# A change to a kernel

A Trainium2 kernel in raw Bass. Each change is traced through the code before it is run; then its result is given, and at the end why.

## The inputs

From the reference program:

~~~python
kernel_name = 'mk_macaron_d1_jaxref_r8_7745a9'
~~~

The reference program's inputs, by name, type and shape:

~~~text
L0_attn_x: float32 [8, 1024, 128]
L0_attn_Wq: float32 [128, 128]
L0_attn_bq: float32 [128]
L0_attn_Wk: float32 [128, 128]
L0_attn_bk: float32 [128]
L0_attn_Wv: float32 [128, 128]
L0_attn_bv: float32 [128]
L0_attn_Wo: float32 [128, 128]
L0_attn_bo: float32 [128]
L0_ffn_wqkv: float32 [2, 128, 1536]
L0_ffn_q_scale: float32 [2, 64]
L0_ffn_k_scale: float32 [2, 64]
L0_ffn_wo: float32 [2, 512, 128]
L0_ffn_ln_g: float32 [2, 128]
L0_ffn_ln_b: float32 [2, 128]
L0_ffn_w1: float32 [2, 128, 682]
L0_ffn_b1: float32 [2, 682]
L0_ffn_w2: float32 [2, 341, 128]
L0_ffn_b2: float32 [2, 128]
~~~

## The kernel

This version passes the check below. Parts that the changes do not touch are left out, as marked.

~~~python
from contextlib import ExitStack
import numpy as np
import concourse.bass as bass
from concourse import mybir
F32 = mybir.dt.float32
BF16 = mybir.dt.bfloat16
ACT = mybir.ActivationFunctionType
ALU = mybir.AluOpType
AX_X = mybir.AxisListType.X
P = 128
HEADS, DH, WIN = 8, 64, 64
INNER = HEADS * DH
HALF = P // 2
DEPTH = 2
LAYERS = 2 * DEPTH
HID = int(P * 4 * 2 / 3)
HID_CHUNKS = [(c, min(P, HID - c)) for c in range(0, HID, P)]
GROUP = 4
# ... lines 19 to 25 stand in the diff
def rotary_tables(n):
    half = np.arange(0, DH, 2, dtype=np.float32)
    inv_freq = (1.0 / (10000.0 ** (half / DH).astype(np.float64))).astype(np.float32)
    t = np.arange(n, dtype=np.float32)
    freqs = (t[:, None] * inv_freq[None, :]).astype(np.float64)
    base = ((half + 0.4 * DH) / (1.4 * DH)).astype(np.float32)
# ... lines 32 to 38 stand in the diff
    return out.astype(np.float32)
def window_masks():
    i = np.arange(P)[:, None] % WIN
# ... lines 42 to 47 left out
        self.L, self.row, self.n, self.m = L, row, n, m
class Group:
    def __init__(self, L, row, n, pairs, i):
        self.L, self.row, self.n, self.pairs, self.i = L, row, n, pairs, i
# ... lines 52 to 54 left out
def wait(engine, semaphore, value):
    if value > 0:
        engine.wait_ge(semaphore, value)
def before(t, k, times=1):
    return times * (t.n + 1 - k)
def macaron(nc, x_in, wq_in, bq_in, wk_in, bk_in, wv_in, bv_in, wo_att_in, bo_in,
            wqkv_in, qs_in, ks_in, wo_in, lng_in, lnb_in, w1_in, b1_in, w2_in, b2_in,
            rot_in, mask_in, id_in, out):
    B, N, D = x_in.shape
    MT = N // P
    NT = B * MT
    NG = NT // GROUP
# ... lines 67 to 71 left out
    with ExitStack() as ctx:
        sb = lambda n, s, dt=F32: ctx.enter_context(nc.sbuf_tensor(n, s, dt))
        sem = lambda n: ctx.enter_context(nc.semaphore(n))
        X = sb("X", [P, NT, D])
        Y = sb("Y", [P, NT, D])
        ident = sb("ident", [P, P])
        neg_half = sb("neg_half", [P, 16])
        ones_row = sb("ones_row", [1, P])
        psum = ctx.enter_context(nc.psum_tensor("psum", [P, 8 * BANK], F32))
        def bank(i, lo=0, hi=BANK, rows=slice(0, P)):
            return psum[rows, i * BANK + lo:i * BANK + hi]
        wqkv = sb("wqkv", [P, 3 * INNER])
        wo = sb("wo", [P, INNER // P, P])
# ... lines 85 to 94 left out
        sin = sb("sin", [P, MT, 2, DH])
        mask = sb("mask", [P, 2, BANK], BF16)
        ident16 = sb("ident16", [P, P], BF16)
        windows16 = sb("windows16", [P, P], BF16)
# ... lines 99 to 114 stand in the diff
            sb(n, [P, MT]) for n in ("half_even", "half_diff", "half_diff_sq", "spread", "spread_eps"))
        mean, var_eps, rstd = (sb(n, [P, 2, MT]) for n in ("mean", "var_eps", "rstd"))
        hid2 = sb("hid2", [P, 2, GCOLS])
# ... lines 118 to 120 left out
        shared = sb("shared", [P, 10 * N])
        h = shared[:, 0:3 * N].rearrange("p (i m d) -> p i m d", i=3, m=MT)
# ... lines 123 to 135 stand in the diff
        xT = qk_cos[:]
# ... lines 137 to 155 left out
        (ident_in, consts_in, consts_done, wa_in, w1_in_sem, w2_in_sem, scales_in, b1_psum, tables_ready,
# ... lines 157 to 170 stand in the diff
         vo_ready, shift_ready, ones_done, g_scores, th_half_ready, th_full_ready, mix_ready, theta_ready,
         top_ready, bias_ready, g_probs_ready, pT_psum, pT_ready, out_psum, g_rsum_ready, g_o, x_ready) = map(
# ... lines 173 to 176 left out
        vprev_ready = [sem(f"vprev_ready{i}") for i in range(4)]
        h_in = [sem(f"h_in{i}") for i in range(3)]
        heads = lambda t: t.rearrange("p (h d) -> p h d", d=DH)
        def tile_at(L, row):
            return Tile(L, row, L * NT + row, row % MT) if 0 <= row < NT else None
        def group_at(L, row):
            return Group(L, row, L * NG + row, L * NP + row // 2, row % 2) if 0 <= row < NG else None
# ... lines 184 to 187 left out
        def fills(L, g):
            return over(L) and g - NG >= -4
# ... lines 190 to 212 left out
        def pair(L, g, c):
            k = 3 * (g - two_pairs_from(L)) + c
# ... lines 215 to 228 stand in the diff
                return None
# ... lines 230 to 234 left out
        def _(sp):
# ... lines 236 to 277 left out
            def load_global():
# ... lines 279 to 281 left out
                for i, t in enumerate((bq_in, bk_in, bv_in)):
                    sp.dma_start(bias[:, i:i + 1], t.rearrange("(p o) -> p o", o=1)).then_inc(w_in, 16)
                sp.dma_start(bo, bo_in.rearrange("(o p) -> o p", o=1)).then_inc(w_in, 16)
            def store(b):
# ... lines 286 to 292 stand in the diff
                    sp.dma_start(vprev[0:WIN, t.m % 4], lo).then_inc(vprev_ready[t.m % 4], 16)
# ... lines 294 to 319 left out
            sp.dma_start(mask32, mask_in.rearrange("t p c -> p t c")).then_inc(consts_in, 16)
# ... lines 321 to 327 stand in the diff
        @block.gpsimd
# ... lines 329 to 340 stand in the diff
                wait(pool, z_ready, 2 * GROUP * (pairs - 1))
                nc.gpsimd.tensor_tensor(rstd[:, pairs % 2, :], var_eps[:, pairs % 2, :], neg_half[:, 0:MT],
                                        ALU.pow).then_inc(rstd_ready, 1)
            def normalise(T, rows):
# ... lines 345 to 350 left out
                nc.gpsimd.tensor_tensor(ln_rstd[:, q:q + n], ln_rstd[:, q:q + n], neg_half[:, 0:n],
                                        ALU.pow).then_inc(ln_root, 1)
                pool.wait_ge(ln_root, len(units))
                for i, row in enumerate(rows):
                    nc.gpsimd.tensor_scalar(Y[:, row, :], X[:, row, :], ln_moments[:, q + i, 0:1],
# ... lines 356 to 364 stand in the diff
                    deviation(L, 0)
                if s == NT - 1:
                    deviation(L, 1)
            def halves(L, g):
# ... lines 369 to 388 left out
        @block.scalar
# ... lines 390 to 406 stand in the diff
                x = x_bank(t)
                nc.scalar.copy(hT[0:HALF, t.m * P:(t.m + 1) * P], bank(x, 0, P, slice(0, HALF))).then_inc(hT_ready, 1)
# ... lines 409 to 415 stand in the diff
                wait(act, v_psum, before(t, 0))
# ... lines 417 to 423 stand in the diff
                    act.wait_ge(probsT_psum, 2 * t.n + i + 1)
                    wait(act, pv_ready, before(t, 1))
                    nc.scalar.copy(probsT[:, cols], bank(6 + i)).then_inc(probsT_ready, 1)
            def rotated(t):
                wait(act, scores_ready, before(t, 2))
                if t.row == 0 and t.L == DEPTH:
                    act.wait_ge(out_psum, NT)
                act.wait_ge(qkT_psum, 2 * t.n + 1)
                src = bank(0).rearrange("p (c n) -> p c n", n=P)
                nc.scalar.copy(kT[:, (t.m + 1) % 4, :, 0:WIN], src[:, :, WIN:P]).then_inc(kT_ready, 1)
                nc.scalar.copy(kT[:, t.m % 4, :, WIN:KT], src).then_inc(kT_ready, 1)
                act.wait_ge(qkT_psum, 2 * t.n + 2)
                nc.scalar.copy(qT[:, t.m % 2].rearrange("p c n -> p (c n)"), bank(qT_bank(t))).then_inc(qT_ready, 1)
            def normal(t):
                act.wait_ge(zT_psum, t.n + 1)
                wait(act, ag_psum, 3 * t.n)
                nc.scalar.copy(zT, bank(7 if t.row else 0)).then_inc(zT_ready, 1)
            def gated(t, c):
                size = HID_CHUNKS[c][1]
                act.wait_ge(ag_psum, 3 * t.n + c + 1)
                wait(act, hid_ready, 3 * t.n + c - 2)
                if c == 0:
                    act.wait_ge(b1_ready, 2 * t.L + 2)
# ... lines 447 to 478 stand in the diff
                gated(t, 0)
                if new:
                    tokens(new)
# ... lines 482 to 485 left out
                if new:
                    squares(new, 1)
# ... lines 488 to 494 stand in the diff
                for kind, i in first_pieces(L, g):
# ... lines 496 to 511 left out
            def global_slot(k):
                if t := query_at(k - 1):
# ... lines 514 to 519 left out
                    nc.scalar.activation(g_probs[:, q, :], theta[:, q, :], ACT.Exp, bias=bias_top[:, q:q + 1],
                                         scale=0.1).then_inc(g_probs_ready, 1)
# ... lines 522 to 547 left out
        def _(dve):
# ... lines 549 to 565 left out
            def gate_biases(L):
# ... lines 567 to 570 left out
                last = HID_CHUNKS[-1][1]
# ... lines 572 to 586 left out
            def maxima(t):
                for i in range(2):
                    s = bank(3 + i).rearrange("p (h k) -> p h k", k=P)
                    wait(dve, scores_ready, before(t, 0))
                    wait(dve, probs_ready, before(t, 1, 2))
# ... lines 592 to 617 stand in the diff
                wait(dve, sum_ready, before(t, 2))
                wait(dve, qkr_ready, before(t, 2))
                if t.row == 0:
                    dve.wait_ge(tables_ready, 4 * t.L + 4)
                    if t.L == DEPTH:
                        dve.wait_ge(g_scores, NT)
                sin_part(t, 0)
                cos_part(t, 0)
            def keys(t):
                dve.wait_ge(sq_ready, 2 * t.n + 2)
                cos_part(t, 1)
                wait(dve, floor_ready, before(t, 1))
                nc.vector.tensor_reduce(ssq[:], sq[:].rearrange("p (h d) -> p h d", d=DH), AX_X,
# ... lines 631 to 638 stand in the diff
            def statistics(L, p):
                pairs = L * NP + p
                hp, q = h[:, pairs % 3], pairs % 2
                dve.wait_ge(h_in[pairs % 3], 48 * (pairs // 3 + 1))
                for m in range(MT):
                    nc.vector.bn_stats(stats[:, m, :], hp[:, m, :]).then_inc(stats_ready, 1)
                dve.wait_ge(stats_ready, MT * (pairs + 1))
# ... lines 646 to 666 left out
            def product(t, c):
                size = HID_CHUNKS[c][1]
                dve.wait_ge(gate_ready, 3 * t.n + c + 1)
                wait(dve, mlp_ready, t.n - 1)
                nc.vector.scalar_tensor_tensor(
                    out=hid[c][0:size, t.i, :], in0=bank(pair(t.L, t.row, c)[0][0], rows=slice(0, size)),
                    scalar=b1g[0:size, 0, c:c + 1], in1=gate[c][0:size, :],
                    op0=ALU.add, op1=ALU.mult).then_inc(hid_ready, 1)
# ... lines 675 to 697 left out
            def local_slot(L, s):
# ... lines 699 to 720 stand in the diff
                    keys(t)
# ... lines 722 to 734 left out
                if s == NT - 2:
                    centre(group_at(L, 1))
                if s == NT - 1:
# ... lines 738 to 745 stand in the diff
                if u := group_at(L, g + 1):
                    centre(u)
                if u := group_at(L, g - 2):
# ... lines 749 to 842 left out
            nc.vector.memset(neg_half[:], -0.5).then_inc(consts_done, 1)
            nc.vector.memset(ones_row[:], 1.0).then_inc(consts_done, 1)
# ... lines 845 to 851 stand in the diff
            dve.wait_ge(ident_in, 16)
            nc.vector.tensor_copy(ident16[:], ident[:]).then_inc(consts_done, 1)
# ... lines 854 to 860 left out
            residual(group_at(LAYERS - 1, NG - 2))
            residual(group_at(LAYERS - 1, NG - 1))
        @block.tensor
        def _(pe):
            def gate_offsets(L):
                pe.wait_ge(w1_in_sem, 16 * 9 * (L + 1))
                wait(pe, zT_ready, NG * L)
                if L == DEPTH:
                    pe.wait_ge(vo_ready, 3 * B)
                for half in range(2):
                    for c, (lo, size) in enumerate(HID_CHUNKS):
                        col = half * 3 + c
                        last = nc.tensor.matmul(bank(7, col, col + 1, slice(0, size)),
# ... lines 874 to 907 stand in the diff
                    last = nc.tensor.transpose(bank(7 if t.row else 0, k * P, (k + 1) * P), z[:, t.i, k, :], ident[:])
                last.then_inc(zT_psum, 1)
            def combine(t):
                if t.row == 0:
                    pe.wait_ge(w2_in_sem, 16 * 4 * (t.L + 1))
                pe.wait_ge(hid_ready, 3 * t.n + 3)
                if t.row:
                    pe.wait_ge(y_ready, t.n)
                for k in range(GROUP):
                    for c, (lo, size) in enumerate(HID_CHUNKS):
                        rows = size if c < NC - 1 else size + 1
                        last = nc.tensor.matmul(bank(6, k * P, (k + 1) * P),
                                                hid[c][0:rows, t.i, k * P:(k + 1) * P], w2[0:rows, c, :],
                                                start=(c == 0), stop=(c == NC - 1))
                last.then_inc(mlp_ready, 1)
# ... lines 923 to 929 stand in the diff
                    pe.wait_ge(pT_ready, 2 * NT)
                elif t.row == 0:
                    wait(pe, hid_ready, 3 * NG * t.L)
# ... lines 933 to 941 left out
                for hh in range(4):
                    for i in range(2):
# ... lines 944 to 948 left out
                        last = nc.tensor.matmul(bank(3 + i, hh * P, (hh + 1) * P, slice(WIN, P)), q[:, WIN:P],
                                                k[:, WIN:KT], start=False, stop=True, skip_group_check=True)
                last.then_inc(scores_ready, 1)
            def tokens_transpose(t):
                if t.L % DEPTH == 0:
# ... lines 954 to 963 stand in the diff
                    wait(pe, rot_ready, before(t, 1, 6))
                elif t.L == DEPTH:
                    pe.wait_ge(theta_ready, NT - 1)
# ... lines 967 to 997 stand in the diff
                    pe.wait_ge(wa_in, 32 * (t.L + 1))
                wait(pe, hT_ready, before(t, 0, 2))
                if i == 1:
# ... lines 1001 to 1008 stand in the diff
                    wait(pe, rot_ready, before(t, 1, 6))
                nc.tensor.matmul(bank(i), hT[:, t.m * P:(t.m + 1) * P], wqkv[:, i * INNER:(i + 1) * INNER],
# ... lines 1011 to 1018 stand in the diff
                nc.tensor.matmul(bank(v_bank(t)), hT[:, t.m * P:(t.m + 1) * P], wqkv[:, 2 * INNER:3 * INNER],
# ... lines 1020 to 1052 stand in the diff
                if u := tile_at(t.L, t.row + 2):
                    pe.wait_ge(rot_ready, 6 * u.n + 3)
# ... lines 1055 to 1061 stand in the diff
                last.then_inc(qkT_psum, 1)
# ... lines 1063 to 1072 stand in the diff
                last.then_inc(qkT_psum, 1)
            def local_slot(L, s):
                tile = lambda d: tile_at(L, s + d)
                if s < 0:
                    if t := tile(4):
# ... lines 1078 to 1135 stand in the diff
                t = group_at(L, g)
                new = tile_at(L + 1, g - NG + 4) if fills(L, g) else None
# ... lines 1138 to 1144 left out
                if new:
                    project_qk(new, 0)
                gates(t, 2)
                if new:
# ... lines 1149 to 1155 stand in the diff
                combine(group_at(L, g - 1))
                if fills(L, g) and (u := tile_at(L + 1, g - NG + 2)):
                    keys_transpose(u)
                    queries_transpose(u)
            def prepare(n, kind, i):
                par, b = n % 2, piece_bank(n)
                if kind == "w" and i == 0:
                    pe.wait_ge(w_in, 16 * 8)
                    pe.wait_ge(hid_ready, 3 * (NG * (DEPTH - 1) + two_pairs_from(DEPTH - 1)))
                    for j in range(3):
                        last = nc.tensor.transpose(bank(0, j * P, (j + 1) * P), w_att[:, j, :], ident[:])
# ... lines 1167 to 1176 left out
                elif kind == "x":
# ... lines 1178 to 1184 left out
                    for m in range(4 * i, 4 * i + 4):
                        last = nc.tensor.transpose(bank(b, (m % 4) * P, (m % 4 + 1) * P), Y[:, MT * n + m, :], ident[:])
# ... lines 1187 to 1271 left out
~~~

## The check

Each version is built for the chip and then run in the instruction-level simulator with its race detector on. The run must end, and the outputs must be finite and agree with the reference within bounds. A version can fail by a data race, a semaphore race, a deadlock, NaN or inf, wrong values, a read of memory that it has not written, or a refusal by the build. The simulator fills memory that was never written with NaN and refuses most reads of bytes that still belong to an earlier tile.

## Change 1, to the kernel above

~~~diff
--- before.py
+++ after.py
@@ -19,7 +19,7 @@
 GCOLS = GROUP * P
 QK_SCALE = 8.0
 MASKED = -1e30
-HD1 = DH + 1
+NORM_SCALE = 256.0
 BANK = 512
 KT = WIN + P
 VU = P + 3
@@ -32,7 +32,7 @@
     power = (t - n // 2) / float(WIN // 2)
     scale = base[None, :].astype(np.float64) ** power[:, None].astype(np.float64)
     cos, sin = np.cos(freqs), np.sin(freqs)
-    q, k = QK_SCALE * scale, 1.0 / scale
+    q, k = NORM_SCALE * QK_SCALE * scale, NORM_SCALE / scale
     pair = lambda a, b: np.concatenate([a, b], axis=-1)
     out = np.stack([pair(cos * q, cos * q), pair(cos * k, cos * k),
                     pair(-sin * q, sin * q), pair(-sin * k, sin * k)])
@@ -99,16 +99,21 @@
         hT = sb("hT", [P, MT * P + 1])
         sq = sb("sq", [P, 2 * INNER])
         ssq = sb("ssq", [P, 16])
-        ssq_floor = sb("ssq_floor", [P, 16])
-        rnorm = sb("rnorm", [P, 16])
+        ssq_floor = sb("ssq_floor", [P, 2, 16])
+        least = sb("least", [P, 16])
+        log_ssq = sb("log_ssq", [P, 16])
+        rough = sb("rough", [P, 2, 16])
+        step = sb("step", [P, 3, 16])
+        rnorm = sb("rnorm", [P, 2, 16])
         qk_cos = sb("qk_cos", [P, 2, 2 * INNER])
         qk_sin = sb("qk_sin", [P, 2, 2 * INNER])
         qkr = sb("qkr", [P, 2 * INNER])
         qT = sb("qT", [P, 2, 4, P])
         kT = sb("kT", [P, 4, 4, KT])
-        v = sb("v", [P, 4, HEADS, HD1])
-        vprev = sb("vprev", [P, 4, HEADS, HD1])
+        v = sb("v", [P, 4, HEADS, DH])
+        vprev = sb("vprev", [P, 4, HEADS, DH])
         neg_max = sb("neg_max", [P, HEADS])
+        total_probs = sb("total_probs", [P, HEADS])
         rsum = sb("rsum", [P, HEADS])
         stats = sb("stats", [P, MT, 6])
         half_even, half_diff, half_diff_sq, spread, spread_eps = (
@@ -123,13 +128,12 @@
         z = shared[:, 3 * N:4 * N].rearrange("p (i k d) -> p i k d", i=2, k=GROUP)
         zT = shared[:, 4 * N:4 * N + GCOLS]
         gate2 = shared[:, 4 * N + GCOLS:5 * N]
-        o = shared[:, 5 * N:5 * N + INNER]
         oT = shared[:, 5 * N + INNER:6 * N]
         probsT = shared[:, 6 * N:7 * N]
-        probs = shared[:, 7 * N:8 * N]
+        probs = [shared[:, 7 * N:8 * N], shared[:, 9 * N:10 * N]]
         hid01 = shared[:, 8 * N:10 * N].rearrange("p (i c n) -> p i c n", i=2, c=2)
-        mask32 = probs.rearrange("p (t c) -> p t c", t=2)
-        gate = [probs[:, 0:GCOLS], probs[:, GCOLS:2 * GCOLS], gate2]
+        mask32 = probs[0].rearrange("p (t c) -> p t c", t=2)
+        gate = [probs[0][:, 0:GCOLS], probs[0][:, GCOLS:2 * GCOLS], gate2]
         hid = [hid01[:, :, 0, :], hid01[:, :, 1, :], hid2[:]]
         two = lambda lo: shared[:, lo * N:(lo + 2) * N].rearrange("p (i n) -> p i n", i=2)
         th_half, th_full, theta, g_probs, g_probsT = (two(2 * i) for i in range(5))
@@ -157,14 +161,14 @@
          w1g_ready, b1_ready, staged_T, hT_ready, qk_psum, v_psum, sq_ready, v_ready, ssq_ready, floor_ready,
          rnorm_ready, rot_ready, sum_ready, qkr_ready, qkT_psum, qT_ready, kT_ready,
          scores_ready, max_ready, probs_ready, probsT_psum, probsT_ready,
-         pv_ready, rsum_ready, o_ready, oT_psum, oT_ready, attn_ready, x1_ready,
+         pv_ready, total_ready, rsum_ready, share_ready, log_ready, rough_ready, step_ready, oT_ready, attn_ready, x1_ready,
          stats_ready, var_ready, eps_ready, rstd_ready, z_ready, zT_psum, zT_ready, ag_psum,
          gate_ready, hid_ready, mlp_ready, y_ready, half_ready, zero_row,
          ln_stat, ln_var, ln_eps, ln_root, ln_ready, stored) = map(sem, """ident_in consts_in consts_done wa_in
          w1_in_sem w2_in_sem scales_in b1_psum tables_ready w1g_ready b1_ready staged_T hT_ready qk_psum v_psum
          sq_ready v_ready ssq_ready floor_ready rnorm_ready rot_ready sum_ready qkr_ready
          qkT_psum qT_ready kT_ready scores_ready max_ready probs_ready probsT_psum probsT_ready
-         pv_ready rsum_ready o_ready oT_psum oT_ready attn_ready x1_ready stats_ready
+         pv_ready total_ready rsum_ready share_ready log_ready rough_ready step_ready oT_ready attn_ready x1_ready stats_ready
          var_ready eps_ready rstd_ready z_ready zT_psum zT_ready ag_psum gate_ready hid_ready
          mlp_ready y_ready half_ready zero_row ln_stat ln_var ln_eps ln_root ln_ready stored""".split())
         (w_in, wt_psum, wt_ready, fold_psum, fold_ready, xT_psum, xT_ready, proj_psum, proj_ready, vo_psum,
@@ -215,14 +219,16 @@
             if k >= 0:
                 return ((2, 3), (4, 5))[k % 2], 3 if k < 2 else 2
             if g == 0:
-                return ((0, 1), (4, 6), (0, 1))[c], None
+                return ((0, 1), (4, 3), (0, 1))[c], None
             return ((2, 3), (4, 5), (0, 1))[c], 3
         def x_bank(t):
             return 1 if t.L and t.row < 5 else 6
         def v_bank(t):
-            return 0 if t.L and t.row < 3 else 5
+            return 0 if t.L and t.row < 2 else 5
         def qT_bank(t):
             return 1 if t.L and t.row < 2 else 2
+        def refined(t):
+            return t.L * (NT - 4) + t.row - 4
         def norm_units(L, s):
             lo = 2 * (s + 4) + 6
             if L % DEPTH:
@@ -286,7 +292,7 @@
                 sp.wait_ge(half_ready, NG + 2 * (b + 1))
                 sp.dma_start(out_rows[b], X[:, b * MT:(b + 1) * MT, :]).then_inc(stored, 16)
             def local_slot(L, s):
-                if t := tile_at(L, s + 3):
+                if t := tile_at(L, s + 2):
                     wait(sp, v_ready, before(t, 0))
                     sp.dma_start(vprev[WIN:P, t.m % 4], v[0:WIN, t.m % 4]).then_inc(vprev_ready[t.m % 4], 16)
                     lo = v[WIN:P, (t.m - 1) % 4] if t.m else v[0:WIN, 0]
@@ -321,7 +327,6 @@
             load_gates(0)
             for b in range(2, B):
                 load_rows(b)
-            sp.wait_ge(consts_done, 3)
             program(local_slot, mlp_slot, global_slot)
             store(B - 1)
             sp.wait_ge(stored, 16 * B)
@@ -329,12 +334,32 @@
         def _(pool):
             def root(t):
                 wait(pool, floor_ready, before(t, 0))
-                wait(pool, qkr_ready, before(t, 1))
-                nc.gpsimd.tensor_tensor(rnorm[:], ssq_floor[:], neg_half[:], ALU.pow).then_inc(rnorm_ready, 1)
+                wait(pool, qkr_ready, before(t, 2))
+                nc.gpsimd.tensor_tensor(rnorm[:, t.m % 2, :], ssq_floor[:, t.m % 2, :], neg_half[:],
+                                        ALU.pow).then_inc(rnorm_ready, 1)
+            def refine(t):
+                i, r = refined(t), rough[:, t.m % 2, :]
+                pool.wait_ge(rough_ready, i + 1)
+                nc.gpsimd.tensor_tensor(step[:, 0, :], r, r, ALU.mult).then_inc(step_ready, 1)
+                pool.wait_ge(step_ready, 3 * i + 1)
+                nc.gpsimd.tensor_tensor(step[:, 1, :], step[:, 0, :], ssq_floor[:, t.m % 2, :],
+                                        ALU.mult).then_inc(step_ready, 1)
+                pool.wait_ge(step_ready, 3 * i + 2)
+                nc.gpsimd.tensor_scalar(step[:, 2, :], step[:, 1, :], -0.5, 1.5, ALU.mult,
+                                        ALU.add).then_inc(step_ready, 1)
+                pool.wait_ge(step_ready, 3 * i + 3)
+                wait(pool, qkr_ready, before(t, 2))
+                nc.gpsimd.tensor_tensor(rnorm[:, t.m % 2, :], r, step[:, 2, :], ALU.mult).then_inc(rnorm_ready, 1)
             def total(t):
                 wait(pool, rot_ready, before(t, 0, 6))
                 both = qk_cos[:, t.m % 2, :]
                 nc.gpsimd.tensor_tensor(both, both, qk_sin[:, t.m % 2, :], ALU.add).then_inc(sum_ready, 1)
+            def shares(t):
+                wait(pool, rsum_ready, before(t, 0))
+                for i in range(2):
+                    part = probs[t.m % 2][:, i * BANK:(i + 1) * BANK].rearrange("p (h k) -> p h k", k=P)
+                    nc.gpsimd.tensor_tensor(part, part, rsum[:, 4 * i:4 * i + 4].unsqueeze(2).to_broadcast([P, 4, P]),
+                                            ALU.mult).then_inc(share_ready, 1)
             def deviation(L, p):
                 pairs = L * NP + p
                 wait(pool, eps_ready, pairs + 1)
@@ -356,9 +381,14 @@
                                             ln_rstd[:, q + i:q + i + 1], ALU.subtract, ALU.mult).then_inc(ln_ready, 1)
             units = []
             def local_slot(L, s):
-                if t := tile_at(L, s + 4):
+                if s < 0 and (t := tile_at(L, s + 4)):
                     root(t)
                     total(t)
+                if s >= 1 and (t := tile_at(L, s + 3)):
+                    total(t)
+                    refine(t)
+                if t := tile_at(L, s):
+                    shares(t)
                 if rows := norm_units(L, s):
                     normalise(2 * NT * (L // DEPTH) + rows[0], rows)
                 if s == NT - 3:
@@ -390,17 +420,26 @@
         def _(act):
             def exponents(t, i):
                 act.wait_ge(max_ready, 2 * t.n + i + 1)
-                wait(act, probsT_psum, before(t, 1, 2))
+                wait(act, probsT_psum, before(t, 2, 2))
                 if t.row == 0 and t.L == DEPTH:
                     act.wait_ge(out_psum, NT)
                 for c in range(4 * i, 4 * i + 4):
-                    last = nc.scalar.activation(probs[:, c * P:(c + 1) * P], bank(3 + i, (c % 4) * P, (c % 4 + 1) * P),
+                    last = nc.scalar.activation(probs[t.m % 2][:, c * P:(c + 1) * P],
+                                                bank(3 + i, (c % 4) * P, (c % 4 + 1) * P),
                                                 ACT.Exp, bias=neg_max[:, c:c + 1])
                 last.then_inc(probs_ready, 1)
             def squares(t, i):
                 act.wait_ge(qk_psum, 2 * t.n + i + 1)
                 wait(act, ssq_ready, before(t, 1))
-                nc.scalar.activation(sq[:, i * INNER:(i + 1) * INNER], bank(i), ACT.Square).then_inc(sq_ready, 1)
+                nc.scalar.activation(sq[:, i * INNER:(i + 1) * INNER], bank(i), ACT.Square,
+                                     scale=NORM_SCALE).then_inc(sq_ready, 1)
+            def rough_root(t):
+                i = refined(t)
+                wait(act, floor_ready, before(t, 0))
+                nc.scalar.activation(log_ssq[:], ssq_floor[:, t.m % 2, :], ACT.Ln).then_inc(log_ready, 1)
+                act.wait_ge(log_ready, i + 1)
+                wait(act, rnorm_ready, before(t, 2))
+                nc.scalar.activation(rough[:, t.m % 2, :], log_ssq[:], ACT.Exp, scale=-0.5).then_inc(rough_ready, 1)
             def tokens(t):
                 wait(act, staged_T, before(t, 0))
                 wait(act, v_psum, before(t, MT - 1))
@@ -409,7 +448,7 @@
                 nc.scalar.copy(hT[HALF:P, t.m * P + 1:(t.m + 1) * P + 1],
                                bank(x, 0, P, slice(HALF, P))).then_inc(hT_ready, 1)
             def outputs(t):
-                wait(act, oT_psum, before(t, 0))
+                wait(act, pv_ready, before(t, 0))
                 wait(act, attn_ready, before(t, 1))
                 nc.scalar.copy(oT, bank(5)).then_inc(oT_ready, 1)
             def values(t):
@@ -417,7 +456,7 @@
                 wait(act, pv_ready, before(t, 4))
                 if u := tile_at(t.L, t.row - 3):
                     act.wait_ge(vprev_ready[u.m % 4], 32 * (u.n // 4 + 1))
-                nc.scalar.copy(v[:, t.m % 4, :, 0:DH], heads(bank(v_bank(t)))).then_inc(v_ready, 1)
+                nc.scalar.copy(v[:, t.m % 4], heads(bank(v_bank(t)))).then_inc(v_ready, 1)
             def weights(t):
                 for i in range(2):
                     cols = slice(i * BANK, (i + 1) * BANK)
@@ -447,32 +486,39 @@
                 nc.scalar.activation(gate[c][0:size, :], bank(pair(t.L, t.row, c)[0][1], rows=slice(0, size)),
                                      ACT.Gelu, bias=b1g[0:size, 1, c:c + 1]).then_inc(gate_ready, 1)
             def local_slot(L, s):
+                if s == 0:
+                    nc.scalar.preload_act_table_set("natural_log_exp_and_others")
+                if s <= 0 and (t := tile_at(L, s + 4)):
+                    tokens(t)
                 if t := tile_at(L, s + 4):
-                    tokens(t)
-                if t := tile_at(L, s - 2):
-                    outputs(t)
+                    squares(t, 0)
+                if t := tile_at(L, s):
+                    exponents(t, 0)
+                    exponents(t, 1)
                 if s == NT:
                     gated(group_at(L, 0), 0)
                     gated(group_at(L, 0), 1)
+                if t := tile_at(L, s - 1):
+                    weights(t)
+                if s >= 0 and (t := tile_at(L, s + 5)):
+                    tokens(t)
+                if t := tile_at(L, s + 4):
+                    squares(t, 1)
+                if s < 0 and (t := tile_at(L, s + 2)):
+                    values(t)
+                if t := tile_at(L, s + 2):
+                    rotated(t)
+                if t := tile_at(L, s - 1):
+                    outputs(t)
+                if s >= 0 and (t := tile_at(L, s + 2)):
+                    values(t)
+                if s >= 1 and (t := tile_at(L, s + 3)):
+                    rough_root(t)
+                if s == NT - 2:
+                    normal(group_at(L, 0))
                 if s == NT + 1:
                     gated(group_at(L, 0), 2)
                     normal(group_at(L, 1))
-                if t := tile_at(L, s):
-                    exponents(t, 0)
-                if t := tile_at(L, s + 4):
-                    squares(t, 0)
-                if t := tile_at(L, s):
-                    exponents(t, 1)
-                if t := tile_at(L, s + 3):
-                    values(t)
-                if t := tile_at(L, s + 4):
-                    squares(t, 1)
-                if t := tile_at(L, s):
-                    weights(t)
-                if t := tile_at(L, s + 2):
-                    rotated(t)
-                if s == NT - 2:
-                    normal(group_at(L, 0))
             def mlp_slot(L, g):
                 t = group_at(L, g)
                 new = tile_at(L + 1, g - NG + 4) if fills(L, g) else None
@@ -488,7 +534,7 @@
                 if u := group_at(L, g + 1):
                     normal(u)
                 if fills(L, g):
-                    if u := tile_at(L + 1, g - NG + 3):
+                    if u := tile_at(L + 1, g - NG + 2):
                         values(u)
                     if u := tile_at(L + 1, g - NG + 2):
                         rotated(u)
@@ -592,26 +638,20 @@
                     nc.vector.tensor_reduce(neg_max[:, 4 * i:4 * i + 4], s, AX_X, ALU.max,
                                             negate=True).then_inc(max_ready, 1)
             def sums(t):
-                wait(dve, pv_ready, before(t, 0))
-                wait(dve, o_ready, before(t, 1, 2))
-                for i, bk in enumerate((7, 2)):
-                    pv = bank(bk, 0, 4 * HD1).rearrange("p (h d) -> p h d", d=HD1)
-                    nc.vector.reciprocal(rsum[:, 4 * i:4 * i + 4], pv[:, :, DH]).then_inc(rsum_ready, 1)
-            def shares(t):
-                dve.wait_ge(rsum_ready, 2 * t.n + 2)
-                wait(dve, oT_psum, before(t, 1))
-                for i, bk in enumerate((7, 2)):
-                    pv = bank(bk, 0, 4 * HD1).rearrange("p (h d) -> p h d", d=HD1)
-                    nc.vector.tensor_tensor(
-                        heads(o)[:, 4 * i:4 * i + 4, :], pv[:, :, 0:DH],
-                        rsum[:, 4 * i:4 * i + 4].unsqueeze(2).to_broadcast([P, 4, DH]),
-                        ALU.mult).then_inc(o_ready, 1)
+                for i in range(2):
+                    part = probs[t.m % 2][:, i * BANK:(i + 1) * BANK].rearrange("p (h k) -> p h k", k=P)
+                    dve.wait_ge(probs_ready, 2 * t.n + i + 1)
+                    nc.vector.tensor_reduce(total_probs[:, 4 * i:4 * i + 4], part, AX_X, ALU.add).then_inc(total_ready, 1)
+            def inverse_sums(t):
+                dve.wait_ge(total_ready, 2 * t.n + 2)
+                wait(dve, share_ready, before(t, 1, 2))
+                nc.vector.reciprocal(rsum[:], total_probs[:]).then_inc(rsum_ready, 1)
             def norms(t):
                 wait(dve, rnorm_ready, before(t, 0))
                 wait(dve, sum_ready, before(t, 0))
                 wait(dve, qkT_psum, before(t, 1, 2))
                 nc.vector.tensor_tensor(heads(qkr[:]), heads(qk_cos[:, t.m % 2, :]),
-                                        rnorm[:].unsqueeze(2).to_broadcast([P, 16, DH]),
+                                        rnorm[:, t.m % 2, :].unsqueeze(2).to_broadcast([P, 16, DH]),
                                         ALU.mult).then_inc(qkr_ready, 1)
             def queries(t):
                 dve.wait_ge(sq_ready, 2 * t.n + 1)
@@ -631,8 +671,8 @@
                                         ALU.add).then_inc(ssq_ready, 1)
                 sin_part(t, 1)
                 wait(dve, ssq_ready, before(t, 0))
-                wait(dve, rnorm_ready, before(t, 1))
-                nc.vector.tensor_scalar_max(ssq_floor[:], ssq[:], 1e-24).then_inc(floor_ready, 1)
+                wait(dve, rnorm_ready, before(t, 2))
+                nc.vector.tensor_tensor(ssq_floor[:, t.m % 2, :], ssq[:], least[:], ALU.max).then_inc(floor_ready, 1)
             def add_heads(t):
                 wait(dve, attn_ready, before(t, 0))
                 nc.vector.tensor_tensor(Y[:, t.row, :], bank(3, 0, P), Y[:, t.row, :], ALU.add).then_inc(x1_ready, 1)
@@ -699,22 +739,20 @@
                 if s == 0 and L % DEPTH:
                     residual(group_at(L - 1, NG - 2))
                     residual(group_at(L - 1, NG - 1))
-                if s == NT + 1:
-                    product(group_at(L, 0), 1)
                 if t := tile_at(L, s):
                     maxima(t)
-                if t := tile_at(L, s - 1):
-                    sums(t)
                 if s == NT - 2:
                     centre(group_at(L, 0))
+                if t := tile_at(L, s + 4):
+                    queries(t)
                 if t := tile_at(L, s + 2):
                     norms(t)
-                if t := tile_at(L, s - 1):
-                    shares(t)
-                if t := tile_at(L, s + 4):
-                    queries(t)
-                if t := tile_at(L, s - 2):
+                if t := tile_at(L, s):
+                    sums(t)
+                if s <= NT and (t := tile_at(L, s - 2)):
                     add_heads(t)
+                if t := tile_at(L, s):
+                    inverse_sums(t)
                 if s == 0:
                     gate_biases(L)
                 if t := tile_at(L, s + 4):
@@ -738,8 +776,10 @@
                     statistics(L, 1)
                 if s == NT:
                     product(group_at(L, 0), 0)
+                    product(group_at(L, 0), 1)
                 if s == NT + 1:
                     product(group_at(L, 0), 2)
+                    add_heads(tile_at(L, s - 2))
             def mlp_slot(L, g):
                 t = group_at(L, g)
                 new = tile_at(L + 1, g - NG + 4) if fills(L, g) else None
@@ -845,7 +885,7 @@
             dve.wait_ge(loaded[0], 16)
             for lo in (0, 2, 4):
                 moments(lo, range(lo, lo + 2))
-            nc.vector.memset(v[:, :, :, DH:HD1], 1.0).then_inc(consts_done, 1)
+            nc.vector.memset(least[:], NORM_SCALE ** 2 * 1e-24).then_inc(consts_done, 1)
             nc.vector.memset(hT[HALF:P, 0:1], 0.0).then_inc(consts_done, 1)
             nc.vector.memset(h[0:1, :, 0, HALF:P], 0.0).then_inc(consts_done, 1)
             nc.vector.memset(hid2[:], 1.0).then_inc(consts_done, 1)
@@ -874,34 +914,39 @@
                                                 w1[:, half * HID + lo:half * HID + lo + size], lnb[:, 0:1],
                                                 start=True, stop=True)
                 last.then_inc(b1_psum, 1)
-            def gates(t, c):
+            def gates(t, c, halves=(0, 1)):
                 banks, lag = pair(t.L, t.row, c)
                 lo, size = HID_CHUNKS[c]
                 if c == 0:
                     pe.wait_ge(zT_ready, t.n + 1)
-                if t.row == 0 and c == 0:
+                if 0 not in halves:
+                    pass
+                elif t.row == 0 and c == 0:
                     pe.wait_ge(w1g_ready, t.L + 1)
                     pe.wait_ge(rot_ready, 6 * NT * (t.L + 1))
                 elif t.row == 0 and c == 1:
                     pe.wait_ge(probs_ready, 2 * NT * (t.L + 1))
-                    pe.wait_ge(probsT_ready, 2 * NT * (t.L + 1) - 1)
                 elif t.row == 0:
                     pe.wait_ge(hid_ready, 3 * t.n + 1)
+                elif t.row == 1 and c == 0:
+                    pe.wait_ge(hid_ready, 3 * (t.n - 1) + 2)
+                    pe.wait_ge(x1_ready, NT * (t.L + 1))
                 else:
                     pe.wait_ge(hid_ready, 3 * t.n + c + 1 - lag)
-                if t.row == 1 and c == 0:
-                    pe.wait_ge(x1_ready, NT * (t.L + 1))
-                for half in range(2):
+                if t.row == 1 and c == 1:
+                    pe.wait_ge(oT_ready, NT * (t.L + 1))
+                for half in halves:
                     last = nc.tensor.matmul(bank(banks[half], rows=slice(0, size)),
                                             w1g[:, half * HID + lo:half * HID + lo + size], zT,
                                             start=True, stop=True)
-                last.then_inc(ag_psum, 1)
+                if 1 in halves:
+                    last.then_inc(ag_psum, 1)
             def normal_transpose(t):
                 pe.wait_ge(z_ready, GROUP * (t.n + 1))
                 if t.row == 0:
                     pe.wait_ge(kT_ready, 2 * NT * (t.L + 1))
                 elif t.row == 1:
-                    pe.wait_ge(o_ready, 2 * NT * (t.L + 1))
+                    pe.wait_ge(probsT_ready, 2 * NT * (t.L + 1))
                 else:
                     pe.wait_ge(zT_ready, t.n)
                 for k in range(GROUP):
@@ -923,7 +968,6 @@
             def scores(t):
                 wait(pe, qT_ready, before(t, 0))
                 wait(pe, kT_ready, before(t, 0, 2))
-                wait(pe, x1_ready, before(t, 3))
                 wait(pe, probs_ready, before(t, 1, 2))
                 if t.row == 0 and t.L == DEPTH:
                     pe.wait_ge(theta_ready, NT)
@@ -954,10 +998,14 @@
                     pe.wait_ge(ln_ready, 2 * NT * (t.L // DEPTH) + t.row + 1)
                 else:
                     pe.wait_ge(y_ready, (t.L - 1) * NG + t.row // GROUP + 1)
-                if x_bank(t) == 6 and t.row < 5:
+                if x_bank(t) == 6 and t.row < 6:
                     wait(pe, hT_ready, before(t, 1, 2))
+                    if t.L == DEPTH and t.row == 5:
+                        pe.wait_ge(g_o, NT)
+                    elif t.row == 5:
+                        wait(pe, y_ready, NG * t.L)
                 elif x_bank(t) == 6:
-                    wait(pe, probsT_ready, 2 * (t.n - 5) + 1)
+                    wait(pe, probsT_ready, 2 * (t.n - 6) + 1)
                 elif u := tile_at(t.L, t.row - 3):
                     wait(pe, qT_ready, before(u, 0))
                 elif t.row:
@@ -967,31 +1015,21 @@
                 else:
                     wait(pe, hid_ready, 3 * (t.L * NG - 4))
                 nc.tensor.transpose(bank(x_bank(t), 0, P), Y[:, t.row, :], ident[:]).then_inc(staged_T, 1)
-            def heads_transpose(t):
-                wait(pe, o_ready, before(t, 0, 2))
-                if u := tile_at(t.L, t.row + 4):
+            def weigh_values(t):
+                pe.wait_ge(vprev_ready[t.m % 4], 32 * (t.n // 4 + 1))
+                if u := tile_at(t.L, t.row + 3):
                     wait(pe, v_ready, before(u, 0))
                 else:
                     wait(pe, oT_ready, before(t, 1))
-                for c in range(INNER // P):
-                    last = nc.tensor.transpose(bank(5, c * P, (c + 1) * P), o[:, c * P:(c + 1) * P], ident[:])
-                last.then_inc(oT_psum, 1)
-            def weigh_values(t):
-                pe.wait_ge(vprev_ready[t.m % 4], 32 * (t.n // 4 + 1))
-                if u := tile_at(t.L, t.row + 2):
-                    wait(pe, qT_ready, before(u, 0))
-                wait(pe, o_ready, before(t, 1, 2))
                 pe.wait_ge(probsT_ready, 2 * t.n + 2)
-                for h in range(HEADS):
-                    at_h = (h % 2) * BANK + (h // 2) * P
-                    col = (h % 4) * HD1
-                    bk = (7, 2)[h // 4]
-                    nc.tensor.matmul(bank(bk, col, col + HD1, slice(WIN, P)),
-                                     probsT[:, at_h + WIN:at_h + P], v[:, t.m % 4, h, :],
-                                     start=True, stop=True)
-                    last = nc.tensor.matmul(bank(bk, col, col + HD1, slice(0, WIN)),
-                                            probsT[:, at_h:at_h + WIN], vprev[:, t.m % 4, h, :],
-                                            start=True, stop=True)
+                for hh in range(HEADS // 2):
+                    for w, keys in enumerate((vprev, v)):
+                        for i in range(2):
+                            at = i * BANK + hh * P + w * WIN
+                            last = nc.tensor.matmul(bank(5, hh * P + w * WIN, hh * P + (w + 1) * WIN,
+                                                         slice(DH * i, DH * i + DH)),
+                                                    keys[:, t.m % 4, 2 * hh + i, :], probsT[:, at:at + WIN],
+                                                    start=True, stop=True)
                 last.then_inc(pv_ready, 1)
             def project_qk(t, i):
                 if t.row == 0 and i == 0:
@@ -1001,8 +1039,6 @@
                     wait(pe, rot_ready, before(t, 1, 6))
                 elif u := tile_at(t.L, t.row - 3):
                     wait(pe, kT_ready, before(u, 0, 2))
-                elif t.row == 2 and t.L:
-                    wait(pe, v_ready, t.n - 1)
                 elif t.row == 0 and t.L == DEPTH:
                     pe.wait_ge(theta_ready, NT - 1)
                 else:
@@ -1011,8 +1047,8 @@
                                  start=True, stop=True).then_inc(qk_psum, 1)
             def project_v(t):
                 if v_bank(t) == 0:
-                    wait(pe, rot_ready, 6 * (t.n + 1) + 3)
-                elif u := tile_at(t.L, t.row - 5):
+                    wait(pe, rot_ready, 6 * (t.n + 2) + 3)
+                elif u := tile_at(t.L, t.row - 4):
                     wait(pe, oT_ready, before(u, 0))
                 else:
                     wait(pe, v_ready, before(t, 1))
@@ -1020,33 +1056,24 @@
                                  start=True, stop=True).then_inc(v_psum, 1)
             def project_out(t):
                 wait(pe, oT_ready, before(t, 0))
-                if u := tile_at(t.L, t.row + 2):
-                    pe.wait_ge(probs_ready, 2 * u.n + 1)
+                if u := tile_at(t.L, t.row + 3):
+                    wait(pe, qT_ready, before(u, 0))
                 else:
                     wait(pe, x1_ready, before(t, 1))
                 for c in range(INNER // P):
-                    last = nc.tensor.matmul(bank(3, 0, P), oT[:, c * P:(c + 1) * P], wo[:, c, :],
+                    last = nc.tensor.matmul(bank(2, 0, P), oT[:, c * P:(c + 1) * P], wo[:, c, :],
                                             start=(c == 0), stop=(c == INNER // P - 1))
                 last.then_inc(attn_ready, 1)
             def weights_transpose(t, i):
-                pe.wait_ge(probs_ready, 2 * t.n + i + 1)
+                pe.wait_ge(share_ready, 2 * t.n + i + 1)
                 wait(pe, probsT_ready, before(t, 1, 2))
-                if t.row == 0:
-                    if i == 0 and t.L == DEPTH:
-                        pe.wait_ge(g_o, NT)
-                    elif i == 0 and t.L:
-                        wait(pe, y_ready, NG * t.L)
-                    elif i == 0:
-                        pe.wait_ge(hT_ready, before(tile_at(t.L, 4), 0, 2))
-                    else:
-                        pe.wait_ge(b1_ready, 2 * t.L + 2)
-                elif i == 1:
-                    wait(pe, o_ready, before(t, 1, 2))
-                elif u := tile_at(t.L, t.row + 4):
+                if i == 1 and t.row == 0:
+                    pe.wait_ge(b1_ready, 2 * t.L + 2)
+                elif i == 0 and (u := tile_at(t.L, t.row + 5)):
                     wait(pe, hT_ready, before(u, 0, 2))
                 for c in range(4 * i, 4 * i + 4):
                     last = nc.tensor.transpose(bank(6 + i, (c % 4) * P, (c % 4 + 1) * P),
-                                               probs[:, c * P:(c + 1) * P], ident[:])
+                                               probs[t.m % 2][:, c * P:(c + 1) * P], ident[:])
                 last.then_inc(probsT_psum, 1)
             def keys_transpose(t):
                 wait(pe, qkr_ready, before(t, 0))
@@ -1055,7 +1082,7 @@
                 else:
                     wait(pe, kT_ready, before(t, 1, 2))
                 if t.row < 2 and t.L:
-                    pe.wait_ge(v_ready, t.n + 2)
+                    pe.wait_ge(v_ready, t.n + 1)
                 for c in range(4):
                     last = nc.tensor.transpose(bank(0, c * P, (c + 1) * P),
                                                qkr[:, INNER + c * P:INNER + (c + 1) * P], ident[:])
@@ -1063,10 +1090,10 @@
             def queries_transpose(t):
                 if t.row < 2 and t.L:
                     pe.wait_ge(rot_ready, 6 * (t.n + 3))
-                elif t.row < 3:
+                elif t.row < 4:
                     wait(pe, qT_ready, before(t, 1))
-                elif u := tile_at(t.L, t.row - 3):
-                    wait(pe, o_ready, before(u, 0, 2))
+                elif u := tile_at(t.L, t.row - 4):
+                    wait(pe, x1_ready, before(u, 0))
                 for c in range(4):
                     last = nc.tensor.transpose(bank(qT_bank(t), c * P, (c + 1) * P),
                                                qkr[:, c * P:(c + 1) * P], ident[:])
@@ -1078,58 +1105,50 @@
                         tokens_transpose(t)
                         project_qk(t, 0)
                         project_qk(t, 1)
-                    if t := tile(3):
+                    if t := tile(2):
                         project_v(t)
+                        keys_transpose(t)
+                        queries_transpose(t)
+                elif s < NT:
+                    if s == 0:
+                        tokens_transpose(tile(4))
+                        if L % DEPTH:
+                            combine(group_at(L - 1, NG - 1))
+                        if L == 0:
+                            pe.wait_ge(consts_done, 10)
+                    scores(tile(0))
+                    if t := tile(4):
+                        project_qk(t, 0)
+                        project_qk(t, 1)
+                    if t := tile(-2):
+                        project_out(t)
+                    if t := tile(2):
+                        project_v(t)
+                    if s == 0:
+                        gate_offsets(L)
+                    if t := tile(-1):
+                        weights_transpose(t, 0)
+                        weights_transpose(t, 1)
+                    if t := tile(5):
+                        tokens_transpose(t)
                     if t := tile(2):
                         keys_transpose(t)
                         queries_transpose(t)
-                elif s == 0:
-                    tokens_transpose(tile(4))
-                    if L % DEPTH:
-                        combine(group_at(L - 1, NG - 1))
-                    project_qk(tile(4), 0)
-                    if L == 0:
-                        pe.wait_ge(consts_done, 10)
-                    scores(tile(0))
-                    project_v(tile(3))
-                    project_qk(tile(4), 1)
-                    gate_offsets(L)
-                    weights_transpose(tile(0), 0)
-                    weights_transpose(tile(0), 1)
-                    keys_transpose(tile(2))
-                    queries_transpose(tile(2))
-                elif s < NT:
-                    scores(tile(0))
-                    if t := tile(4):
-                        tokens_transpose(t)
-                    if t := tile(-2):
-                        heads_transpose(t)
-                    weigh_values(tile(-1))
-                    if t := tile(4):
-                        project_qk(t, 0)
-                    if t := tile(3):
-                        project_v(t)
-                    if t := tile(4):
-                        project_qk(t, 1)
-                    if t := tile(-2):
-                        project_out(t)
-                    weights_transpose(tile(0), 0)
-                    weights_transpose(tile(0), 1)
-                    if t := tile(2):
-                        keys_transpose(t)
-                        queries_transpose(t)
+                    if t := tile(-1):
+                        weigh_values(t)
                     if s == NT - 2:
                         normal_transpose(group_at(L, 0))
                     if s == NT - 1:
                         gates(group_at(L, 0), 0)
                 elif s == NT:
-                    heads_transpose(tile(-2))
+                    project_out(tile(-2))
                     gates(group_at(L, 0), 1)
+                    weights_transpose(tile(-1), 0)
+                    weights_transpose(tile(-1), 1)
+                    gates(group_at(L, 0), 2, halves=(0,))
                     weigh_values(tile(-1))
-                    project_out(tile(-2))
+                    gates(group_at(L, 0), 2, halves=(1,))
                 else:
-                    heads_transpose(tile(-2))
-                    gates(group_at(L, 0), 2)
                     normal_transpose(group_at(L, 1))
                     project_out(tile(-2))
             def mlp_slot(L, g):
@@ -1149,7 +1168,7 @@
                     project_qk(new, 1)
                 if u := group_at(L, g + 1):
                     normal_transpose(u)
-                if fills(L, g) and (u := tile_at(L + 1, g - NG + 3)):
+                if fills(L, g) and (u := tile_at(L + 1, g - NG + 2)):
                     project_v(u)
                 if len(pieces) > 1:
                     prepare(0, *pieces[1])
~~~

### Trace

1. The diff in order.
- Constants: HD1 goes and NORM_SCALE = 256 arrives; the rotary tables are scaled by 256.
- Buffers: ssq_floor, rough and rnorm get two slots; step has three; least, log_ssq and total_probs are new. v and vprev lose the ones column, o is dropped, and probs gets a second slot at shared 9N:10N.
- Semaphores: total_ready, share_ready, log_ready, rough_ready and step_ready arrive; o_ready and oT_psum leave.
- `pair` for g == 0, c == 1 becomes (4, 3). v_bank's range narrows.
- SP: the vprev copy moves to s+2; the consts wait goes.
- Pool: root, refine, total and shares.
- ACT: exponents into two slots, scaled squares, rough_root, outputs gated on pv_ready, new slot order.
- DVE: sums over probs, inverse_sums, norms, the `least` floor, new slot order.
- PE: gates by halves, x_bank waits, weigh_values straight into bank 5, project_out into bank 2, new waits and slot order.

2. Norm scale. Squares use scale=256, so ssq grows by 65536 and the root shrinks by 256; the tables multiply by 256. The floor is 65536·1e-24, which matches. `rough` is exp(-0.5·ln ssq), and one Newton step computes r(1.5 - 0.5·r²·ssq). The algebra returns 1/sqrt. `least` is written by a memset at the place of the old ones memset, so the count on consts_done is kept. This part holds.

3. Refinement index. refined(t) = L(NT-4)+row-4. The first refined tile is row 4 at s=1 on ACT and Pool. For L=0 i=0, so step waits are 1, 2, 3; for row NT-1, i = NT-5; L=1 row 4 gives NT-4. The count is continuous. Pool operands are all SBUF, so no PSUM rule is touched. rough's two slots wait for rnorm of the tile two earlier, and rnorm is produced after both reads of rough. log_ssq is rewritten only after ACT's own Exp of the tile before is known complete: earlier in the same slot, rotated of that tile waits for qkT_psum, which follows its qkr_ready, its rnorm_ready and so the rough_ready that this Exp raises. No fault found here.

4. Probabilities. Do sums read before shares rewrite? inverse_sums waits total_ready 2n+2, which follows both reductions, and shares waits rsum_ready n+1. weights_transpose waits share_ready 2n+i+1. Exponents for tile t wait probsT_psum for tile t-2, which used the same slot. rsum is rewritten after share_ready 2n. The shares broadcast [P,4,P] has the shape of the part. The chain closes.

5. weigh_values. The output rows are DH·i to DH·i+64 of bank 5, and the columns are hh·128+w·64. The stationary operand is keys [128, 64] and the moving one is probsT [128, 64]. This gives the transposed output directly: head 2hh+i lands on partitions 64i.., chunk hh, which is the layout wo wants. Every matmul is start and stop, on columns of its own or another quadrant, so cleared bits cost nothing.

6. project_out and its reader. The writer is now `nc.tensor.matmul(bank(2, 0, P), oT[...], wo[...])`. The waits agree with bank 2: it waits for qT_ready of row+3, a bank-2 reader, and queries_transpose into bank 2 waits for x1_ready of row-4. Who reads the result? add_heads: `wait(dve, attn_ready, before(t, 0))`, then `nc.vector.tensor_tensor(Y[:, t.row, :], bank(3, 0, P), Y[:, t.row, :], ALU.add)`. That line is a context line of the diff, still bank 3. Bank 3 holds scores, since maxima reads bank(3 + i). So at slot s=2 of layer 0, row 0 of Y receives the scores of tile 2, head columns 0 to 127, and the attention output in bank 2 is never read.

7. Is that bank-3 read ordered with the writes of bank 3? scores lost `wait(pe, x1_ready, before(t, 3))`. Middle trip s=5: DVE runs maxima(5), queries(9), norms(7), sums(5), add_heads(3). PE issues queries_transpose(7) in slot 5, which waits for x1_ready of tile 3, before scores(6). That orders the pair. At s=2, queries_transpose(4) waits for x1 of tile 0, so this is ordered too.

8. Last trips. At s=NT-2 tile(2) does not exist, so queries_transpose and its x1 wait are absent. DVE runs sums(NT-2), then add_heads(NT-4) on bank 3. PE goes on to scores(NT-1), which waits for qT, kT and `probs_ready, before(t, 1, 2)`, that is, the exponents of NT-2. PE's waits in slot NT-2 after scores(NT-2) are share_ready of NT-3, probsT of NT-4 and NT-3, vprev_ready of NT-3, oT of NT-4, and kT_ready and z_ready for group 0, whose centre call stands earlier in the DVE order than sums. project_out(NT-4) also waits for qT of row NT-1. None follows add_heads(NT-4). DVE itself does its second reduction of sums(NT-2) after the same probs_ready count before it reads bank 3, so PE's write to bank 3 and DVE's read have no order. The `x1_ready` wait of project_out(NT-3) comes after scores(NT-1).

9. At s=NT, PE issues project_out(NT-2), whose attn_ready releases add_heads(NT-2), and next gates(group 0, 1). Where `pair` returns (4, 3), half 1 of it writes bank 3, after waiting only for probs_ready 2·NT. add_heads(NT-2) reads bank 3 with no order to it. Whether a given layer takes (4, 3) rests on two_pairs_from, which is left out; step 8 does not need it. The Trainium skill's PSUM page says a TensorE write and a VectorE read of one bank and quadrant at once raise PSUM_COLLISION and give wrong data.

10. Values. The scores probably carry -1e30 at masked places (the mask's matmul lines are left out), so Y may become about -1e30 and its variance may overflow. The stored result cannot be right in any case. The remaining moved waits, for x_bank rows ≥ 6 (probsT of row-6 while weights_transpose waits for hT of row+5) and for v_bank 5 (oT of row-4), pair up with their counterparts.

11. Weighing. The stale `bank(3, 0, P)` in add_heads makes wrong values certain at the end of the run, possibly non-finite ones through the mask. The same read is unordered against scores(NT-1) in layer 0 on every schedule, and the race detector should meet this before any output is compared. The forecast is a data race on PSUM bank 3, with non-finite or wrong values as the next candidates.

Verdict before the run: it fails with a data race (chance of passing: 3 in 100).

### Result

The version deadlocked.

~~~text
DeadlockException: Deadlock detected!
simulate(): machine quiescent with 13 timeline(s) still parked — deadlock:
  Core 0: DVE waits for an instruction of its own.
  Core 0: DVE is stuck at I-19153 (TensorTensor, kernel.py:625): qkr_ready (Sem122) is 0 and must be >= 1. DVE I-19158 (TensorTensor, kernel.py:653) would add 1, but comes 4 instructions after this wait, on the same engine; 255 more instructions would add to it.
  Core 0: ACT is stuck at I-5556 (TensorCopy, kernel.py:472): qkT_psum (Sem123) is 0 and must be >= 1. PE I-31986 (Matmult, kernel.py:1087) would add 1, but comes 4 instructions after I-31982, where PE is stuck; 511 more instructions would add to it.
  Core 0: SP is stuck a
~~~

## Trying a fix

DVE's wait is qkr_ready >= 1 in queries(tile 2), `before(t, 2)` with n = 2; norms(tile 0) would add it. At s = -2 the change calls queries before norms, so DVE waits on itself. PE's keys_transpose(0) and ACT's rotated(0), waiting for qkT_psum >= 1, follow; the SP line is cut. A repair must call norms first, since both tiles share one qk_cos slot. The same slip stands on ACT at s = 1: outputs(0) waits for pv_ready 1, weigh_values(0) first waits for v_ready 4, and values(3) comes after outputs(0). Values must go first, because bank 5 must be read before it is overwritten. Step 6's stale bank 3 in add_heads would fail next, so it becomes bank 2.

~~~diff
--- before.py
+++ after.py
@@ -509,8 +509,8 @@
                 if t := tile_at(L, s + 2):
                     rotated(t)
+                if s >= 0 and (t := tile_at(L, s + 2)):
+                    values(t)
                 if t := tile_at(L, s - 1):
                     outputs(t)
-                if s >= 0 and (t := tile_at(L, s + 2)):
-                    values(t)
                 if s >= 1 and (t := tile_at(L, s + 3)):
                     rough_root(t)
@@ -676,5 +676,5 @@
             def add_heads(t):
                 wait(dve, attn_ready, before(t, 0))
-                nc.vector.tensor_tensor(Y[:, t.row, :], bank(3, 0, P), Y[:, t.row, :], ALU.add).then_inc(x1_ready, 1)
+                nc.vector.tensor_tensor(Y[:, t.row, :], bank(2, 0, P), Y[:, t.row, :], ALU.add).then_inc(x1_ready, 1)
             def statistics(L, p):
                 pairs = L * NP + p
@@ -744,8 +744,8 @@
                 if s == NT - 2:
                     centre(group_at(L, 0))
+                if t := tile_at(L, s + 2):
+                    norms(t)
                 if t := tile_at(L, s + 4):
                     queries(t)
-                if t := tile_at(L, s + 2):
-                    norms(t)
                 if t := tile_at(L, s):
                     sums(t)
~~~

Norms(s+2) needs only sums, roots and transposes of earlier slots, and values(s+2) needs only project_v, so both cycles open. Bank 2 already has its waits through qT_ready and x1_ready. No count or buffer changes. The open risks are the left-out slots of SP and DVE between layers, which must match the moved vprev copy, and same-engine reuse of least and total_probs without a wait of its own. Chance of passing: 66 in 100.

The patched version passed the check.

The pass confirms that both cycles are open and that `add_heads` reads the bank that `project_out` writes; no hunk was tested alone, and the version was not run on a chip. The patch cures the fault, giving up two of the change's call orders. The forecast's "values(s+2) needs only project_v" is false: `values` also waits for `pv_ready` and `vprev_ready`, which earlier slots supply. The left-out slots of SP and DVE between layers cannot be checked by reading here; for them only the pass speaks.

## Why change 1 failed

An engine that waits on a semaphore cannot reach its own later increment. That follows from the code; the Trainium skill's PSUM page adds that VectorE's queue is strict FIFO, so a chip would hang too. Before the change `norms` stood ahead of `queries`. The second cycle breaks the same rule across two engines. Before the change, `heads_transpose`, which wrote the output to bank 5, waited for a `v_ready` that ACT had raised a slot earlier.

The trace in hindsight. Step 7 wrote the failing order, "maxima(5), queries(9), norms(7)", and used it only for bank 3. The unchanged line `wait(dve, qkr_ready, before(t, 2))` gives 8 for tile 9 in layer 0, while `norms` of tile 7 makes the eighth increment and comes later. No step visited the negative slots, where the same check fails first.

Step 5 checked the layout of `weigh_values` but not its `v_ready` wait against ACT's order. Step 10 then said that the waits for bank 5 pair up with their counterparts. Both missed the second cycle.

Steps 6 to 8 describe a real fault in `add_heads`, which the patched version does not have. Step 11 forecast its race "on every schedule" and wrong values at the end of the run, but DVE stops before slot 0, so the failing version reaches neither. The race itself was not run.

To carry over. When calls are reordered inside one engine's pipelined slot, check each moved call's waits against increments made by the same engine, starting at the first slot where the wait value becomes positive. Check also the waits that a moved call's own increments serve. Then do the same for cycles through other engines, before looking for races.
